# A change to a kernel

A Trainium2 kernel in raw Bass for eight cores. Each change is traced through the code before it is run; then its result is given, and at the end why.

## The inputs

From the reference program:

~~~python
kernel_name = 'mk_prb_d1_jaxref_1024_896dfb'
def setup_inputs(seed: int = 0):
    np.random.seed(seed)
    _w = jnp.asarray
    def _L0_attn_setup():
        import jax, jax.numpy as jnp
        import numpy as np
        D_MODEL = 1024
        B, S = (4, 4096)
        def _linear_scan(x_scan, a):
            def combine(l, r):
                al, xl = l
                ar, xr = r
                return (al * ar, ar * xl + xr)
            _, h = jax.lax.associative_scan(combine, (a, x_scan), axis=1)
            return h
        key = jax.random.key(seed)
        ks = jax.random.split(key, 4)
        scale = 1.0 / np.sqrt(D_MODEL)
        return {'x': jax.random.normal(ks[0], (B, S, D_MODEL), dtype=jnp.float32), 'Wg': jax.random.normal(ks[1], (D_MODEL, D_MODEL), dtype=jnp.float32) * scale, 'bg': jnp.zeros((D_MODEL,), dtype=jnp.float32), 'Wv': jax.random.normal(ks[2], (D_MODEL, D_MODEL), dtype=jnp.float32) * scale, 'bv': jnp.zeros((D_MODEL,), dtype=jnp.float32), 'Wd': jax.random.normal(ks[3], (D_MODEL, D_MODEL), dtype=jnp.float32) * scale, 'bd': jnp.ones((D_MODEL,), dtype=jnp.float32)}
    _L0_attn_in = _L0_attn_setup()
    def _L0_ffn_setup():
        import jax, jax.numpy as jnp
        import numpy as np
        HIDDEN = 1024
        INNER = 4096
        def _weight_quant(w):
            scale = 1.0 / jnp.clip(jnp.mean(jnp.abs(w)), 1e-05)
            wq = jnp.clip(jnp.round(w * scale), -1.0, 1.0) / scale
            return w + jax.lax.stop_gradient(wq - w)
        def _act_quant(x):
            scale = 127.0 / jnp.clip(jnp.max(jnp.abs(x), axis=-1, keepdims=True), 1e-05)
            xq = jnp.clip(jnp.round(x * scale), -128.0, 127.0) / scale
            return x + jax.lax.stop_gradient(xq - x)
        def _bitlinear(x, w):
            return jnp.einsum('bsi,oi->bso', _act_quant(x), _weight_quant(w))
        key = jax.random.key(seed)
        k0, k1, k2, k3 = jax.random.split(key, 4)
        x = jax.random.normal(k0, (4, 2048, HIDDEN), dtype=jnp.float32)
        w_gate = jax.random.normal(k1, (INNER, HIDDEN), dtype=jnp.float32) / np.sqrt(HIDDEN)
        w_up = jax.random.normal(k2, (INNER, HIDDEN), dtype=jnp.float32) / np.sqrt(HIDDEN)
        w_down = jax.random.normal(k3, (HIDDEN, INNER), dtype=jnp.float32) / np.sqrt(INNER)
        return {'x': x, 'w_gate': w_gate, 'w_up': w_up, 'w_down': w_down}
    _L0_ffn_in = _L0_ffn_setup()
    _d = {
        "L0_attn_x": _L0_attn_in["x"],
        "L0_attn_Wg": _L0_attn_in["Wg"],
        "L0_attn_bg": _L0_attn_in["bg"],
        "L0_attn_Wv": _L0_attn_in["Wv"],
        "L0_attn_bv": _L0_attn_in["bv"],
        "L0_attn_Wd": _L0_attn_in["Wd"],
        "L0_attn_bd": _L0_attn_in["bd"],
        "L0_ffn_w_gate": _L0_ffn_in["w_gate"],
        "L0_ffn_w_up": _L0_ffn_in["w_up"],
        "L0_ffn_w_down": _L0_ffn_in["w_down"],
    }
    _x0 = _d["L0_attn_x"]
    _d["L0_attn_x"] = jax.random.normal(jax.random.fold_in(jax.random.key(seed), 1), (8, 4096, 1024), dtype=_x0.dtype)
    del _x0
    return _d
~~~

## The kernel

This version passes the check below.

~~~python
import numpy as np
import concourse.bass as bass
import concourse.mybir as mybir
from concourse.bass_utils import run_bass_kernel_spmd
from contextlib import ExitStack
F32 = mybir.dt.float32
BF16 = mybir.dt.bfloat16
FP8 = mybir.dt.float8e4
I32 = mybir.dt.int32
AF = mybir.ActivationFunctionType
OP = mybir.AluOpType
AX = mybir.AxisListType
MAGIC = 12582912.0
RSQRT_SEED = 1597463007.0
T_TOK = 4096
D = 1024
INNER = 4096
TB = 512
NB = T_TOK // TB
NT = T_TOK // 128
EPS = 1e-5
SB0 = 16512
A0 = SB0
B0 = A0 + 32768
C0 = B0 + 32768
D0 = C0 + 32768
E0 = D0 + 65536
class Sem:
    def __init__(self, name):
        self.name = name
        self.h = None
        self.n = 0
class Line:
    def __init__(self, sem):
        self.sem = sem
        self.code = []
        self.passed = {}
    def need(self, toks):
        for tok in toks:
            if tok is None:
                continue
            sem, val = tok
            if self.passed.get(sem.name, 0) < val:
                self.passed[sem.name] = val
                self.code.append(lambda e, _s=sem, _v=val: e.wait_ge(_s.h, _v))
    def do(self, build, *toks):
        self.need(toks)
        sem = self.sem
        sem.n += 1
        self.code.append(lambda e, _b=build, _s=sem: _b(e).then_inc(_s.h, 1))
        return (sem, sem.n)
    def plain(self, build, *toks):
        self.need(toks)
        self.code.append(lambda e, _b=build: _b(e))
    def dma(self, sem, build, *toks):
        self.need(toks)
        sem.n += 16
        self.code.append(lambda e, _b=build, _s=sem: _b(e).then_inc(_s.h, 16))
        return (sem, sem.n)
    def run(self, e):
        for f in self.code:
            f(e)
def build_program():
    nc = bass.Bass("TRN2", target_bir_lowering=False)
    d_x = nc.dram_tensor("x", [T_TOK, D], F32, kind="ExternalInput").ap()
    d_xT = nc.dram_tensor("xT", [NB, 8, 128, TB], F32, kind="ExternalInput").ap()
    d_wa = nc.dram_tensor("wattn", [24, 128, 1024], F32, kind="ExternalInput").ap()
    d_w = [nc.dram_tensor(n, [16, 128, 2048], F32, kind="ExternalInput").ap()
           for n in ("wgate", "wup", "wdown")]
    d_bias = nc.dram_tensor("biasT", [128, 24], F32, kind="ExternalInput").ap()
    d_cst = nc.dram_tensor("consts", [128, 4], F32, kind="ExternalInput").ap()
    d_idf = nc.dram_tensor("identf", [128, 128], F32, kind="ExternalInput").ap()
    d_ones = nc.dram_tensor("ones", [128, 128], F32, kind="ExternalInput").ap()
    d_out = nc.dram_tensor("out", [NB, 8, 128, TB], F32, kind="ExternalOutput").ap()
    d_hT = nc.dram_tensor("scr_hT", [NB, 8, 128, TB], F32, kind="Internal").ap()
    es = ExitStack()
    def at(name, shape, dt, off):
        return nc.alloc_sbuf_tensor_at(name, shape, dt, offset=off)
    with es:
        Wq = [at("Wgq", [128, 16384 * 2], FP8, A0), at("Wuq", [128, 16384 * 2], FP8, B0),
              at("Wdq", [128, 16384 * 2], FP8, C0)]
        wa_stage = [at(f"wast{j}", [128, 1024], F32, C0 + j * 4096) for j in range(8)]
        wq_stage = [at(f"wqst{j}", [128, 2048], F32, C0 + j * 8192) for j in range(4)]
        wq_stage16 = [at(f"wqsh{j}", [128, 2048], BF16, C0 + j * 8192) for j in range(4)]
        wd_stage = [at(f"wdst{j}", [128, 2048], F32, D0 + 32768 + j * 8192) for j in range(4)]
        wd_stage16 = [at(f"wdsh{j}", [128, 2048], BF16, D0 + 32768 + j * 8192) for j in range(4)]
        Wa = at("Wa", [128, 24 * 1024], BF16, D0)
        xnT = [at(f"xnT{j}", [128, 8, TB], BF16, D0 + 49152 + j * 8192) for j in range(2)]
        qT = [at(f"qT{j}", [128, 32, TB], BF16, D0 + j * 32768) for j in range(2)]
        o = E0
        xs_off = [o, o + 4096]
        o += 8192
        tr = [at(f"tr{j}", [128, 1024], BF16, o + j * 2048) for j in range(3)]
        o += 6144
        xqT_off = o
        xqT = [at(f"xqT{j}", [128, 8, 128], BF16, o + j * 2048) for j in range(2)]
        o += 4096
        hx = [at(f"hx{j}", [128, TB], F32, o + j * 2048) for j in range(4)]
        xt = hx[2:4]
        o += 8192
        bc_off = o
        bc = at("bc", [128, TB], F32, o)
        o += 2048
        H_off = o
        H = at("H", [128, INNER], F32, o)
        o += 16384
        xin = [at("xin0", [128, D], F32, xs_off[0]), at("xin1", [128, D], F32, xs_off[1]),
               at("xin2", [128, D], F32, H_off + 8192), at("xin3", [128, D], F32, H_off + 12288)]
        sg = [at("sg0", [128, TB], F32, H_off), at("sg1", [128, TB], F32, H_off + 2048)]
        th = [at("th0", [128, TB], F32, H_off + 4096), at("th1", [128, TB], F32, xqT_off + 2048)]
        sd = [at("sd0", [128, TB], F32, H_off + 6144), at("sd1", [128, TB], F32, bc_off)]
        sm = {"o": o}
        def small(name, cols, dt=F32):
            t = at(name, [128, cols], dt, sm["o"])
            sm["o"] += -(-cols * 4 // 32) * 32
            return t
        idf = small("idf", 128)
        ones = small("ones_sb", 128)
        diag = small("diag", 128)
        bias = small("bias", 24)
        cst = small("cst", 4)
        carry = small("carry", 8)
        mv = at("mv", [128, NT, 2], F32, sm["o"])
        sm["o"] += NT * 8
        rstd = small("rstd", NT)
        bn = at("bn", [128, 4, 12], F32, sm["o"])
        sm["o"] += 192
        ve = small("ve", 4)
        n1 = small("n1", 4)
        n2 = small("n2", 4)
        acc = small("acc", 48)
        wsc = small("wsc", 24)
        dx = small("dx", 4)
        q_s = small("q_s", 16)
        dpall = small("dpall", NT)
        assert sm["o"] <= 229344, sm["o"]
        pb = [nc.alloc_psum_tensor(f"pb{j}", [128, 512], F32) for j in range(8)]
        sems = {}
        def sem(name):
            s = Sem(name)
            s.h = es.enter_context(nc.semaphore(name))
            sems[name] = s
            return s
        G = sem("G")
        pe, dve, act = Line(sem("PE_s")), Line(sem("DVE_s")), Line(sem("ACT_s"))
        sp, pool = Line(None), Line(None)
        XL = [sem(f"XL{j}") for j in range(4)]
        WL = [sem(f"WL{j}") for j in range(8)]
        UL = [sem(f"UL{j}") for j in range(4)]
        DL = [sem(f"DL{j}") for j in range(4)]
        TR = [sem(f"TR{j}") for j in range(3)]
        HS = [sem(f"HS{j}") for j in range(4)]
        HL = [sem(f"HL{j}") for j in range(2)]
        XT = [sem(f"XT{j}") for j in range(2)]
        OS = [sem(f"OS{j}") for j in range(2)]
        C_MAGIC = cst[:, 0:1]
        C_NMAGIC1 = cst[:, 1:2]
        for dst, src in ((cst, d_cst), (bias, d_bias), (idf, d_idf), (ones, d_ones)):
            pool.dma(G, lambda e, o=dst, i=src: e.dma_start(out=o[:], in_=i))
        consts_in = (G, G.n)
        ring = {"n": 0, "free": [None, None, None]}
        def turn(fill, out_ap, *out_free):
            j = ring["n"] % 3
            ring["n"] += 1
            full = fill(tr[j], ring["free"][j])
            tok = sp.dma(TR[j], lambda e, o=out_ap, i=tr[j]: e.dma_start_transpose(o, i[:]),
                         full, *out_free)
            ring["free"][j] = tok
            return tok
        x_free = [None] * 4
        x_full = {}
        xnT_full = {}
        xnT_free = {}
        def load_x(i, j):
            x_full[i] = sp.dma(XL[j], lambda e, o=xin[j], i_=d_x[i * 128:(i + 1) * 128, :]:
                               e.dma_start(out=o[:], in_=i_), x_free[j])
        bn_done = {}
        def stats(i, j):
            t = i % 4
            a = dve.do(lambda e, o=bn[:, t, 0:6], i_=xin[j][:, 0:512]: e.bn_stats(o, i_), x_full[i])
            b = dve.do(lambda e, o=bn[:, t, 6:12], i_=xin[j][:, 512:1024]: e.bn_stats(o, i_))
            bn_done[i] = dve.do(lambda e, o=mv[:, i, :], i_=bn[:, t, :]: e.bn_aggr(o, i_), a, b)
        rstd_done = {}
        def newton(b):
            var4 = mv[:, 4 * b:4 * b + 4, 1]
            y = rstd[:, 4 * b:4 * b + 4]
            yi = y.bitcast(I32)
            t = dve.do(lambda e: e.tensor_scalar(ve[:], var4, EPS, None, OP.add), bn_done[4 * b + 3])
            t = dve.do(lambda e: e.tensor_scalar(n1[:].bitcast(I32), ve[:].bitcast(I32), 1, None, OP.logical_shift_right), t)
            t = dve.do(lambda e: e.tensor_scalar(yi, n1[:].bitcast(I32), -1.0, RSQRT_SEED, OP.mult, OP.add), t)
            for _ in range(3):
                t = dve.do(lambda e: e.tensor_tensor(n1[:], y, y, OP.mult), t)
                t = dve.do(lambda e: e.scalar_tensor_tensor(n2[:], n1[:], -0.5, ve[:], OP.mult, OP.mult), t)
                t = dve.do(lambda e: e.scalar_tensor_tensor(y, n2[:], 1.5, y, OP.add, OP.mult), t)
            rstd_done[b] = t
        def norm(i, j):
            b, t = divmod(i, 4)
            def fill(tile, free):
                tok = dve.do(lambda e, o=tile, i_=xin[j], m=mv[:, i, 0:1], r=rstd[:, i:i + 1]:
                             e.tensor_scalar(o[:], i_[:], m, r, OP.subtract, OP.mult),
                             rstd_done[b], free)
                x_free[j] = tok
                return tok
            tok = turn(fill, xnT[b % 2][:, :, t * 128:(t + 1) * 128], xnT_free.get(b - 2))
            xnT_full.setdefault(b, []).append(tok)
        wa_full = {}
        wa_free = {}
        wa_cast = {}
        def load_wa(t):
            wa_full[t] = sp.dma(WL[t % 8], lambda e, o=wa_stage[t % 8], i_=d_wa[t]:
                                e.dma_start(out=o[:], in_=i_), wa_free.get(t - 8))
        def cast_wa(t):
            m, mat = divmod(t, 3)
            dst, src = Wa[:, t * 1024:(t + 1) * 1024], wa_stage[t % 8]
            if mat == 0 or (mat == 2 and m % 2):
                tok = act.do(lambda e: e.activation(dst, src[:], AF.Copy, bias=0.0, scale=1.0), wa_full[t])
            else:
                tok = dve.do(lambda e: e.tensor_copy(dst, src[:]), wa_full[t])
            wa_free[t] = tok
            wa_cast[t] = tok
        visits = [(0, 0, u) for u in range(16)] + [(1, 0, u) for u in range(16)]
        visits += [(0, 1, u) for u in range(16)] + [(1, 1, u) for u in range(16)]
        visits += [(2, 0, u) for u in range(16)]
        n_c = len(visits)
        visits += [(2, 1, u) for u in range(16)]
        v_full = {}
        v_done = {}
        sc_done = {}
        wq_done = {0: {}, 1: {}, 2: {}}
        abs_done = {}
        def stage_of(v):
            return (wq_stage[v % 4], wq_stage16[v % 4], UL[v % 4]) if v < n_c else \
                (wd_stage[v % 4], wd_stage16[v % 4], DL[v % 4])
        def load_visit(v, *toks):
            mat, _, u = visits[v]
            buf, _, s = stage_of(v)
            free = v_done.get(v - 4) if v != n_c and (v < n_c or v >= n_c + 4) else None
            v_full[v] = sp.dma(s, lambda e: e.dma_start(out=buf[:], in_=d_w[mat][u]), free, *toks)
        def visit(v):
            mat, second, u = visits[v]
            buf, half, _ = stage_of(v)
            c = 8 * mat
            if not second:
                tok = act.do(lambda e, a=acc[:, mat * 16 + u:mat * 16 + u + 1]:
                             e.activation(buf[:], buf[:], AF.Abs, bias=0.0, scale=1.0, accum_out=a), v_full[v])
                v_done[v] = tok
                abs_done[mat] = tok
                return
            dst = Wq[mat][:, u * 2048:(u + 1) * 2048]
            if u % 2 == 0:
                tok = dve.do(lambda e, s=wsc[:, c + 3:c + 4]:
                             e.tensor_scalar(dst, buf[:], s, None, OP.is_lt, saturate=False),
                             v_full[v], sc_done[mat])
                tok = dve.do(lambda e, s=wsc[:, c + 2:c + 3]:
                             e.scalar_tensor_tensor(dst, buf[:], s, dst, OP.is_gt, OP.subtract, saturate=False), tok)
            else:
                tok = act.do(lambda e, s=wsc[:, c:c + 1]:
                             e.activation(buf[:], buf[:], AF.Identity, bias=C_MAGIC, scale=s),
                             v_full[v], sc_done[mat])
                tok = act.do(lambda e: e.activation(half[:], buf[:], AF.Relu, bias=C_NMAGIC1, scale=1.0), tok)
                tok = dve.do(lambda e: e.tensor_scalar(dst, half[:], 2.0, -1.0, OP.min, OP.add, saturate=False), tok)
            v_done[v] = tok
            wq_done[mat][u] = tok
        misc_free = {"t": None}
        def mean_sum(mat):
            return dve.do(lambda e, o=wsc[:, 8 * mat + 5:8 * mat + 6], i=acc[:, mat * 16:mat * 16 + 16]:
                          e.tensor_reduce(o, i, AX.X, OP.add), abs_done[mat])
        def mean_bcast(mat, tok):
            return pe.do(lambda e, r=wsc[:, 8 * mat + 5:8 * mat + 6]:
                         e.matmul(pb[7][:, 0:1], ones[:], r, start=True, stop=True), tok, misc_free["t"])
        def mean_scales(mat, tok):
            c = 8 * mat
            col = [wsc[:, c + k:c + k + 1] for k in range(6)]
            t = dve.do(lambda e: e.tensor_scalar(col[4], pb[7][:, 0:1], 1.0 / (D * INNER), EPS, OP.mult, OP.max), tok)
            misc_free["t"] = t
            t = dve.do(lambda e: e.reciprocal(col[0], col[4]), t)
            t = dve.do(lambda e: e.reciprocal(col[1], col[0]), t)
            t = dve.do(lambda e: e.tensor_scalar(col[2], col[1], 0.5, None, OP.mult), t)
            sc_done[mat] = dve.do(lambda e: e.tensor_scalar(col[3], col[1], -0.5, None, OP.mult), t)
        xq_full = {}
        xq_scale = {}
        xqT_free = {}
        def ffn_x1(i):
            j = i % 2
            x = xin[j]
            s = [q_s[:, k:k + 1] for k in range(4)]
            t = dve.do(lambda e, m=mv[:, i, 0:1], r=rstd[:, i:i + 1]:
                       e.tensor_scalar(x[:], x[:], m, r, OP.subtract, OP.mult), x_full[i])
            t = dve.do(lambda e: e.tensor_reduce(s[0], x[:], AX.X, OP.max, apply_absolute_value=True), t)
            t = dve.do(lambda e: e.tensor_scalar(s[1], s[0], EPS, None, OP.max), t)
            t2 = dve.do(lambda e: e.reciprocal(s[2], s[1]), t)
            ts = dve.do(lambda e: e.tensor_scalar(s[3], s[2], 127.0, None, OP.mult), t2)
            xq_scale[i] = dve.do(lambda e, o=dx[:, 2 * j:2 * j + 1], w=wsc[:, 1:2]:
                                 e.tensor_scalar(o, s[1], 1.0 / 127.0, w, OP.mult, OP.mult),
                                 sc_done[0], silu_done.get(i - 2))
            xq_scale[i] = dve.do(lambda e, o=dx[:, 2 * j + 1:2 * j + 2], w=wsc[:, 9:10]:
                                 e.tensor_scalar(o, s[1], 1.0 / 127.0, w, OP.mult, OP.mult), sc_done[1])
            xq_round[i] = act.do(lambda e: e.activation(x[:], x[:], AF.Identity, bias=C_MAGIC, scale=s[3]), ts)
        xq_round = {}
        silu_done = {}
        def ffn_x2(i):
            j = i % 2
            def fill(tile, free):
                tok = dve.do(lambda e, o=tile: e.tensor_scalar(o[:], xin[j][:], -MAGIC, None, OP.add),
                             xq_round[i], free)
                x_free[j] = tok
                return tok
            xq_full[i] = turn(fill, xqT[j][:], xqT_free.get(i - 2) if i > 1 else scan_done.get(63))
        load_x_order = [(0, j) for j in range(4)]
        for i, j in load_x_order:
            load_x(j, j)
        n_wa = {"n": 0}
        def load_wa_to(n):
            while n_wa["n"] < min(n, 24):
                load_wa(n_wa["n"])
                n_wa["n"] += 1
        load_wa_to(8)
        dve.need([consts_in])
        act.need([consts_in])
        pe.need([consts_in])
        t0 = dve.do(lambda e: e.memset(carry[:], 0.0))
        carry_tok = [t0] * 8
        for j in range(4):
            stats(j, j)
        newton(0)
        for j in range(4):
            norm(j, j)
        for t in range(6):
            cast_wa(t)
        bank_free = [None] * 8
        h_free = [None] * 4
        h_stored = {}
        scan_done = {}
        step_rel = {}
        nv = {"load": 0, "done": 0}
        def loads_to(n):
            while nv["load"] < min(n, n_c):
                v = nv["load"]
                load_visit(v, *([wa_free[16 + 2 * v], wa_free[17 + 2 * v]] if v < 4 else []))
                nv["load"] += 1
        def visits_to(n):
            while nv["done"] < min(n, n_c):
                loads_to(nv["done"] + 1)
                visit(nv["done"])
                nv["done"] += 1
                loads_to(nv["done"] + 4)
        mean_tok = {}
        for b in range(NB):
            for m in range(8):
                s = 8 * b + m
                base = 3 * (s % 2)
                if b == 0:
                    load_wa_to(8 + 3 * (m + 1))
                if m == 0 and b + 1 < NB:
                    for j in range(4):
                        load_x(4 * (b + 1) + j, j)
                if b == NB - 1 and m == 0:
                    load_x(0, 0)
                    load_x(1, 1)
                toks = []
                for mat in range(3):
                    t = 3 * m + mat
                    bank = pb[base + mat]
                    pe.need([bank_free[base + mat]])
                    if m == 0 and mat == 0:
                        pe.need(xnT_full[b])
                    if b == 0:
                        pe.need([wa_cast[t]])
                    for k in range(8):
                        def mm(e, l=Wa[:, t * 1024 + k * 128:t * 1024 + (k + 1) * 128],
                               r=xnT[b % 2][:, k, :], o=bank[:], k=k):
                            return e.matmul(o, l, r, start=(k == 0), stop=(k == 7))
                        if k < 7:
                            pe.plain(mm)
                        else:
                            toks.append(pe.do(mm))
                if m == 7:
                    xnT_free[b] = toks[2]
                p = s % 2
                fr = scan_done.get(s - 2)
                a1 = act.do(lambda e, o=sg[p], i=pb[base], c=bias[:, m:m + 1]:
                            e.activation(o[:], i[:], AF.Sigmoid, bias=c, scale=1.0), toks[0], fr)
                a2 = act.do(lambda e, o=th[p], i=pb[base + 1], c=bias[:, 8 + m:9 + m]:
                            e.activation(o[:], i[:], AF.Tanh, bias=c, scale=1.0), toks[1])
                a3 = act.do(lambda e, o=sd[p], i=pb[base + 2], c=bias[:, 16 + m:17 + m]:
                            e.activation(o[:], i[:], AF.Sigmoid, bias=c, scale=1.0), toks[2])
                bank_free[base], bank_free[base + 1], bank_free[base + 2] = a1, a2, a3
                a4 = act.do(lambda e, o=sd[p]: e.activation(o[:], o[:], AF.Copy, bias=0.001, scale=0.998), a3)
                hj = s % 4
                d1 = dve.do(lambda e, o=sg[p], i=th[p]: e.tensor_tensor(o[:], o[:], i[:], OP.mult), a2)
                d2 = dve.do(lambda e, o=hx[hj], a=sd[p], i=sg[p], c=carry[:, m:m + 1]:
                            e.tensor_tensor_scan(o[:], a[:], i[:], c, OP.mult, OP.add),
                            a4, d1, h_free[hj], carry_tok[m])
                scan_done[s] = d2
                carry_tok[m] = dve.do(lambda e, o=carry[:, m:m + 1], i=hx[hj][:, TB - 1:TB]:
                                      e.tensor_copy(o, i), d2)
                h_free[hj] = h_stored[(b, m)] = sp.dma(
                    HS[hj], lambda e, o=d_hT[b, m], i=hx[hj]: e.dma_start(out=o, in_=i[:]), d2)
                h_free[hj] = h_stored[(b, m)]
                if b == 0 and m < 6:
                    for t in range(3 * (m + 2), 3 * (m + 3)):
                        cast_wa(t)
                if b + 1 < NB:
                    if 1 <= m <= 4:
                        stats(4 * (b + 1) + m - 1, m - 1)
                    if m == 5:
                        newton(b + 1)
                        norm(4 * (b + 1), 0)
                        norm(4 * (b + 1) + 1, 1)
                    if m == 6:
                        norm(4 * (b + 1) + 2, 2)
                        norm(4 * (b + 1) + 3, 3)
                if s == 7:
                    loads_to(4)
                if s >= 8:
                    visits_to((s - 7) * 64 // 54)
                for mat in (0, 1):
                    if mat in abs_done and mat not in mean_tok and nv["done"] >= 16 * (mat + 1):
                        mean_tok[mat] = [s, mean_sum(mat), None]
                    if mat in mean_tok and mat not in sc_done and s == mean_tok[mat][0] + 1:
                        mean_scales(mat, mean_bcast(mat, mean_tok[mat][1]))
                if s == 62:
                    ffn_x1(0)
                if s == 63:
                    ffn_x2(0)
        visits_to(64)
        attn_done = (pe.sem, pe.sem.n)
        h_w = {}
        q_done = {}
        stt_done = {}
        qT_full = {}
        down_done = {}
        ev_done = {}
        bc_tok = {"full": None, "free": None}
        dp_done = {}
        last_scan = scan_done[63]
        def quant_scales(i):
            s = [q_s[:, 4 + k:5 + k] for k in range(8)]
            t = dve.do(lambda e: e.tensor_reduce(s[2], H[:, 3072:4096], AX.X, OP.max, apply_absolute_value=True),
                       stt_done[(i, 7)])
            t = dve.do(lambda e: e.tensor_reduce(s[3], q_s[:, 4:7], AX.X, OP.max), t)
            t = dve.do(lambda e: e.tensor_scalar(s[4], s[3], EPS, None, OP.max), t)
            t2 = dve.do(lambda e: e.reciprocal(s[5], s[4]), t)
            t2 = dve.do(lambda e: e.tensor_scalar(s[6], s[5], 127.0, None, OP.mult), t2)
            dp_done[i] = dve.do(lambda e, o=dpall[:, i:i + 1], w=wsc[:, 17:18]:
                                e.tensor_scalar(o, s[4], 1.0 / 127.0, None, OP.mult), t)
            return t2
        def quant_round(i, pc, tok):
            hp = H[:, pc * 1024:(pc + 1) * 1024]
            q_done[(i, pc, 0)] = act.do(lambda e: e.activation(hp, hp, AF.Identity, bias=C_MAGIC, scale=q_s[:, 10:11]),
                                        tok)
        def quant_turn(i, pc):
            b, t = divmod(i, 4)
            hp = H[:, pc * 1024:(pc + 1) * 1024]
            def fill(tile, free):
                tok = dve.do(lambda e, o=tile: e.tensor_scalar(o[:], hp, -MAGIC, None, OP.add),
                             q_done[(i, pc, 0)], free)
                q_done[(i, pc, 1)] = tok
                return tok
            free = down_done.get((b - 2, 7)) if b >= 2 else (attn_done if b == 0 else v_done[n_c + 15])
            more = [v_done[n_c + k] for k in range(12, 16)] if b == 1 else []
            tok = turn(fill, qT[b % 2][:, pc * 8:(pc + 1) * 8, t * 128:(t + 1) * 128], free, *more)
            qT_full.setdefault(b, []).append(tok)
        def down_scale(i):
            t = dve.do(lambda e, c=dpall[:, i:i + 1], w=wsc[:, 17:18]:
                       e.tensor_scalar(diag[:], idf[:], c, w, OP.mult, OP.mult), dp_done[i], sc_done[2], misc_mm["t"])
            k = i % 4
            misc_mm["t"] = pe.do(lambda e, o=pb[7][:, k * 128:(k + 1) * 128]:
                                 e.matmul(o, ones[:], diag[:], start=True, stop=True), t, misc_free["t"])
            if k == 3:
                bc_tok["full"] = act.do(lambda e: e.activation(bc[:], pb[7][:], AF.Copy, bias=0.0, scale=1.0),
                                        misc_mm["t"], bc_tok["free"])
                misc_free["t"] = bc_tok["full"]
        misc_mm = {"t": None}
        gcount = {"load": 0, "done": 0}
        hx_full = {}
        hx_free = [h_stored[(7, 4)], h_stored[(7, 5)]]
        xt_free = [h_stored[(7, 6)], h_stored[(7, 7)]]
        def load_hx(g):
            b, m = divmod(g, 8)
            j = g % 2
            t1 = sp.dma(HL[j], lambda e: e.dma_start(out=hx[j][:], in_=d_hT[b, m]), hx_free[j], h_stored[(b, m)])
            t2 = sp.dma(XT[j], lambda e: e.dma_start(out=xt[j][:], in_=d_xT[b, m]), xt_free[j])
            hx_full[g] = (t1, t2)
        def down(g, bank):
            b, m = divmod(g, 8)
            j = g % 2
            pe.need([bank_free[bank]])
            if m == 0:
                pe.need(qT_full[b])
            if g < 8:
                pe.need([wq_done[2][2 * m], wq_done[2][2 * m + 1]])
            for c in range(32):
                def mm(e, l=Wq[2][:, (m * 32 + c) * 128:(m * 32 + c + 1) * 128], r=qT[b % 2][:, c, :],
                       o=pb[bank][:], c=c):
                    return e.matmul(o, l, r, start=(c == 0), stop=(c == 31))
                if c < 31:
                    pe.plain(mm)
                else:
                    down_done[(b, m)] = pe.do(mm)
            a = dve.do(lambda e: e.tensor_tensor(hx[j][:], hx[j][:], xt[j][:], OP.add), *hx_full[g])
            t = dve.do(lambda e: e.tensor_tensor(xt[j][:], pb[bank][:], bc[:], OP.mult),
                       down_done[(b, m)], bc_tok["full"], a)
            bank_free[bank] = t
            bc_tok["free"] = t
            t = dve.do(lambda e: e.tensor_tensor(hx[j][:], hx[j][:], xt[j][:], OP.add), t)
            xt_free[j] = t
            hx_free[j] = sp.dma(OS[j], lambda e: e.dma_start(out=d_out[b, m], in_=hx[j][:]), t)
            if g + 2 < 64:
                load_hx(g + 2)
        load_hx(0)
        load_hx(1)
        place = {}
        for g in range(64):
            b, m = divmod(g, 8)
            if b == 0:
                place[(5 * 8 + 1 + 3 * m)] = g
            elif b < 6:
                place[(4 * (b + 1) + m // 2) * 8 + 3 + 4 * (m % 2)] = g
            elif b == 6 and m < 6:
                place[(28 + m // 2) * 8 + 3 + 4 * (m % 2)] = g
        wv = {"load": n_c, "done": n_c}
        pair = 0
        qtok = None
        for i in range(NT):
            if i + 2 < NT:
                load_x(i + 2, i % 2)
            for s in range(8):
                sl = 8 * i + s
                pg, pu = 2 * (sl % 3), 2 * (sl % 3) + 1
                for mat, bank in ((0, pg), (1, pu)):
                    pe.need([bank_free[bank]])
                    if s == 0 and mat == 0:
                        pe.need([xq_full[i]])
                    if i == 0:
                        pe.need([wq_done[mat][2 * s], wq_done[mat][2 * s + 1]])
                    for k in range(8):
                        def mm(e, l=xqT[i % 2][:, k, :], r=Wq[mat][:, (s * 8 + k) * 512:(s * 8 + k + 1) * 512],
                               o=pb[bank][:], k=k):
                            return e.matmul(o, l, r, start=(k == 0), stop=(k == 7))
                        if k < 7:
                            pe.plain(mm)
                        else:
                            tok = pe.do(mm)
                    if mat == 0:
                        g_tok = tok
                    else:
                        u_tok = tok
                if s == 7:
                    xqT_free[i] = u_tok
                if i > 0 and s == 0:
                    quant_round(i - 1, 0, qtok)
                    quant_round(i - 1, 1, None)
                    quant_turn(i - 1, 0)
                    quant_turn(i - 1, 1)
                if i > 0 and s == 1:
                    quant_round(i - 1, 2, None)
                    quant_turn(i - 1, 2)
                if i > 0 and s == 2:
                    quant_round(i - 1, 3, None)
                    quant_turn(i - 1, 3)
                hs = H[:, s * 512:(s + 1) * 512]
                free = q_done[(i - 1, s // 2, 1)] if i > 0 else last_scan
                a = act.do(lambda e, o=hs, p=pb[pg], c=dx[:, 2 * (i % 2):2 * (i % 2) + 1]:
                           e.activation(o, p[:], AF.Silu, bias=0.0, scale=c), g_tok, free, xq_scale[i])
                bank_free[pg] = a
                if s == 7:
                    silu_done[i] = a
                t = dve.do(lambda e, o=hs, p=pb[pu], c=dx[:, 2 * (i % 2) + 1:2 * (i % 2) + 2]:
                           e.scalar_tensor_tensor(o, p[:], c, o, OP.mult, OP.mult), a, u_tok)
                bank_free[pu] = t
                stt_done[(i, s)] = t
                if s == 4:
                    dve.do(lambda e: e.tensor_reduce(q_s[:, 4:5], H[:, 0:2048], AX.X, OP.max,
                                                     apply_absolute_value=True), stt_done[(i, 3)])
                if s == 6:
                    dve.do(lambda e: e.tensor_reduce(q_s[:, 5:6], H[:, 2048:3072], AX.X, OP.max,
                                                     apply_absolute_value=True), stt_done[(i, 5)])
                if s == 7:
                    qtok = quant_scales(i)
                if i + 1 < NT and s == 2:
                    ffn_x1(i + 1)
                if i + 1 < NT and s == 3:
                    ffn_x2(i + 1)
                if i < 2:
                    visits_to(64 + sl + 1)
                if sl == 17:
                    mw = mean_sum(2)
                if sl == 18:
                    mean_scales(2, mean_bcast(2, mw))
                    for v in range(n_c, n_c + 4):
                        load_visit(v, attn_done)
                if 20 <= sl < 36:
                    v = n_c + sl - 20
                    visit(v)
                    if v + 4 < n_c + 16:
                        load_visit(v + 4)
                if i > 0 and i < 5 and s == 7 and i >= 4:
                    for k in range(4):
                        down_scale(k)
                if i >= 5 and s == 0:
                    pass
                if i >= 5 and s == 3:
                    down_scale(i - 1)
                if sl in place:
                    down(place[sl], 6)
        i = NT - 1
        quant_round(i, 0, qtok)
        for pc in range(1, 4):
            quant_round(i, pc, None)
        for pc in range(4):
            quant_turn(i, pc)
        down(54, 6)
        down(55, 0)
        down_scale(i)
        for m in range(8):
            down(56 + m, (1, 2, 3, 4, 5, 6, 0, 1)[m])
        for j in range(2):
            sp.need([(OS[j], OS[j].n)])
        block = es.enter_context(nc.Block())
        @block.sync
        def _(e):
            sp.run(e)
        @block.gpsimd
        def _(e):
            pool.run(e)
        @block.vector
        def _(e):
            dve.run(e)
        @block.scalar
        def _(e):
            act.run(e)
        @block.tensor
        def _(e):
            pe.run(e)
    return nc
_NC_CACHE = {}
def kernel(L0_attn_x, L0_attn_Wg, L0_attn_bg, L0_attn_Wv, L0_attn_bv,
           L0_attn_Wd, L0_attn_bd, L0_ffn_w_gate, L0_ffn_w_up, L0_ffn_w_down):
    f = np.float32
    x = np.ascontiguousarray(np.asarray(L0_attn_x, dtype=f))
    B = x.shape[0]
    wa = np.stack([np.asarray(w, f).reshape(8, 128, 8, 128) for w in (L0_attn_Wg, L0_attn_Wv, L0_attn_Wd)])
    wa = np.ascontiguousarray(wa.transpose(3, 0, 2, 1, 4)).reshape(24, 128, 1024)
    bias = np.concatenate([np.asarray(v, f).reshape(8, 128).T for v in (L0_attn_bg, L0_attn_bv, L0_attn_bd)], axis=1)
    def gate_up(w):
        w = np.asarray(w, f).reshape(8, 512, 2, 4, 128)
        return np.ascontiguousarray(w.transpose(0, 2, 4, 3, 1)).reshape(16, 128, 2048)
    wd = np.asarray(L0_ffn_w_down, f).reshape(8, 128, 2, 16, 128)
    wd = np.ascontiguousarray(wd.transpose(0, 2, 4, 3, 1)).reshape(16, 128, 2048)
    cst = np.zeros((128, 4), f)
    cst[:, 0] = MAGIC
    cst[:, 1] = -(MAGIC - 1.0)
    common = dict(wattn=wa, wgate=gate_up(L0_ffn_w_gate), wup=gate_up(L0_ffn_w_up), wdown=wd,
                  biasT=np.ascontiguousarray(bias), consts=cst, identf=np.eye(128, dtype=f),
                  ones=np.ones((128, 128), f))
    if "nc" not in _NC_CACHE:
        _NC_CACHE["nc"] = build_program()
    nc = _NC_CACHE["nc"]
    in_maps = []
    for b in range(B):
        xT = np.ascontiguousarray(x[b].reshape(NB, TB, 8, 128).transpose(0, 2, 3, 1))
        in_maps.append(dict(x=np.ascontiguousarray(x[b]), xT=xT, **common))
    res = run_bass_kernel_spmd(nc, in_maps, core_ids=list(range(B)))
    outs = [np.asarray(r["out"], f).transpose(0, 3, 1, 2).reshape(T_TOK, D) for r in res.results]
    return np.stack(outs, axis=0)
~~~

## The check

Each version is built for the chip and then run in the instruction-level simulator with its race detector on. The run must end, and the outputs must be finite and agree with the reference within bounds. A version can fail by a data race, a semaphore race, a deadlock, NaN or inf, wrong values, a read of memory that it has not written, or a refusal by the build. The simulator fills memory that was never written with NaN and refuses most reads of bytes that still belong to an earlier tile.

## Change 1, to the kernel above

~~~diff
--- before.py
+++ after.py
@@ -69,9 +69,9 @@
            for n in ("wgate", "wup", "wdown")]
     d_bias = nc.dram_tensor("biasT", [128, 24], F32, kind="ExternalInput").ap()
     d_cst = nc.dram_tensor("consts", [128, 4], F32, kind="ExternalInput").ap()
-    d_idf = nc.dram_tensor("identf", [128, 128], F32, kind="ExternalInput").ap()
     d_ones = nc.dram_tensor("ones", [128, 128], F32, kind="ExternalInput").ap()
     d_out = nc.dram_tensor("out", [NB, 8, 128, TB], F32, kind="ExternalOutput").ap()
+    d_dp = nc.dram_tensor("scr_dp", [NB, 4, 128], F32, kind="Internal").ap()
     d_hT = nc.dram_tensor("scr_hT", [NB, 8, 128, TB], F32, kind="Internal").ap()
     es = ExitStack()
     def at(name, shape, dt, off):
@@ -114,9 +114,8 @@
             t = at(name, [128, cols], dt, sm["o"])
             sm["o"] += -(-cols * 4 // 32) * 32
             return t
-        idf = small("idf", 128)
         ones = small("ones_sb", 128)
-        diag = small("diag", 128)
+        dps = small("dps", NT)
         bias = small("bias", 24)
         cst = small("cst", 4)
         carry = small("carry", 8)
@@ -153,10 +152,11 @@
         HL = [sem(f"HL{j}") for j in range(2)]
         XT = [sem(f"XT{j}") for j in range(2)]
         OS = [sem(f"OS{j}") for j in range(2)]
+        DP, BC = sem("DP"), sem("BC")
         C_MAGIC = cst[:, 0:1]
         C_NMAGIC1 = cst[:, 1:2]
-        for dst, src in ((cst, d_cst), (bias, d_bias), (idf, d_idf), (ones, d_ones)):
-            pool.dma(G, lambda e, o=dst, i=src: e.dma_start(out=o[:], in_=i))
+        for dst, src in ((cst, d_cst), (bias, d_bias), (ones, d_ones)):
+            act.dma(G, lambda e, o=dst, i=src: e.dma_start(out=o[:], in_=i))
         consts_in = (G, G.n)
         ring = {"n": 0, "free": [None, None, None]}
         def turn(fill, out_ap, *out_free):
@@ -315,7 +315,6 @@
                 load_wa(n_wa["n"])
                 n_wa["n"] += 1
         load_wa_to(8)
-        dve.need([consts_in])
         act.need([consts_in])
         pe.need([consts_in])
         t0 = dve.do(lambda e: e.memset(carry[:], 0.0))
@@ -351,12 +350,9 @@
                 base = 3 * (s % 2)
                 if b == 0:
                     load_wa_to(8 + 3 * (m + 1))
-                if m == 0 and b + 1 < NB:
+                if b == 0 and m == 1:
                     for j in range(4):
-                        load_x(4 * (b + 1) + j, j)
-                if b == NB - 1 and m == 0:
-                    load_x(0, 0)
-                    load_x(1, 1)
+                        load_x(4 + j, j)
                 toks = []
                 for mat in range(3):
                     t = 3 * m + mat
@@ -400,16 +396,22 @@
                 if b == 0 and m < 6:
                     for t in range(3 * (m + 2), 3 * (m + 3)):
                         cast_wa(t)
-                if b + 1 < NB:
-                    if 1 <= m <= 4:
-                        stats(4 * (b + 1) + m - 1, m - 1)
-                    if m == 5:
-                        newton(b + 1)
-                        norm(4 * (b + 1), 0)
-                        norm(4 * (b + 1) + 1, 1)
-                    if m == 6:
-                        norm(4 * (b + 1) + 2, 2)
-                        norm(4 * (b + 1) + 3, 3)
+                n, late = b + 1, 3 if b == 0 else 0
+                if n < NB:
+                    if m - late in (0, 1):
+                        for j in (2 * (m - late), 2 * (m - late) + 1):
+                            stats(4 * n + j, j)
+                    if m - late == 2:
+                        newton(n)
+                    if m - late in (2, 3):
+                        for j in (2 * (m - late) - 4, 2 * (m - late) - 3):
+                            norm(4 * n + j, j)
+                if m - late == 4 and b + 2 < NB:
+                    for j in range(4):
+                        load_x(4 * (b + 2) + j, j)
+                if m == 4 and b + 2 == NB:
+                    load_x(0, 0)
+                    load_x(1, 1)
                 if s == 7:
                     loads_to(4)
                 if s >= 8:
@@ -419,9 +421,9 @@
                         mean_tok[mat] = [s, mean_sum(mat), None]
                     if mat in mean_tok and mat not in sc_done and s == mean_tok[mat][0] + 1:
                         mean_scales(mat, mean_bcast(mat, mean_tok[mat][1]))
-                if s == 62:
+                if s == 58:
                     ffn_x1(0)
-                if s == 63:
+                if s == 59:
                     ffn_x2(0)
         visits_to(64)
         attn_done = (pe.sem, pe.sem.n)
@@ -461,17 +463,13 @@
             more = [v_done[n_c + k] for k in range(12, 16)] if b == 1 else []
             tok = turn(fill, qT[b % 2][:, pc * 8:(pc + 1) * 8, t * 128:(t + 1) * 128], free, *more)
             qT_full.setdefault(b, []).append(tok)
-        def down_scale(i):
-            t = dve.do(lambda e, c=dpall[:, i:i + 1], w=wsc[:, 17:18]:
-                       e.tensor_scalar(diag[:], idf[:], c, w, OP.mult, OP.mult), dp_done[i], sc_done[2], misc_mm["t"])
-            k = i % 4
-            misc_mm["t"] = pe.do(lambda e, o=pb[7][:, k * 128:(k + 1) * 128]:
-                                 e.matmul(o, ones[:], diag[:], start=True, stop=True), t, misc_free["t"])
-            if k == 3:
-                bc_tok["full"] = act.do(lambda e: e.activation(bc[:], pb[7][:], AF.Copy, bias=0.0, scale=1.0),
-                                        misc_mm["t"], bc_tok["free"])
-                misc_free["t"] = bc_tok["full"]
-        misc_mm = {"t": None}
+        def down_scale(b):
+            cols = slice(4 * b, 4 * b + 4)
+            t = dve.do(lambda e, w=wsc[:, 17:18]: e.tensor_scalar(dps[:, cols], dpall[:, cols], w, None, OP.mult),
+                       dp_done[4 * b + 3], sc_done[2])
+            t = sp.dma(DP, lambda e: e.dma_start(out=d_dp[b].rearrange("t p -> p t"), in_=dps[:, cols], allow_slow_non_contiguous=True), t)
+            row = d_dp[b].rearrange("(o t) p -> o (t p)", o=1).to_broadcast([128, TB])
+            bc_tok["full"] = sp.dma(BC, lambda e: e.dma_start(out=bc[:], in_=row), t, bc_tok["free"], last_scan)
         gcount = {"load": 0, "done": 0}
         hx_full = {}
         hx_free = [h_stored[(7, 4)], h_stored[(7, 5)]]
@@ -595,13 +593,10 @@
                     visit(v)
                     if v + 4 < n_c + 16:
                         load_visit(v + 4)
-                if i > 0 and i < 5 and s == 7 and i >= 4:
-                    for k in range(4):
-                        down_scale(k)
-                if i >= 5 and s == 0:
-                    pass
-                if i >= 5 and s == 3:
-                    down_scale(i - 1)
+                if i == 4 and s == 7:
+                    down_scale(0)
+                if i >= 8 and i % 4 == 0 and s == 0:
+                    down_scale(i // 4 - 1)
                 if sl in place:
                     down(place[sl], 6)
         i = NT - 1
@@ -612,7 +607,7 @@
             quant_turn(i, pc)
         down(54, 6)
         down(55, 0)
-        down_scale(i)
+        down_scale(NB - 1)
         for m in range(8):
             down(56 + m, (1, 2, 3, 4, 5, 6, 0, 1)[m])
         for j in range(2):
@@ -652,8 +647,7 @@
     cst[:, 0] = MAGIC
     cst[:, 1] = -(MAGIC - 1.0)
     common = dict(wattn=wa, wgate=gate_up(L0_ffn_w_gate), wup=gate_up(L0_ffn_w_up), wdown=wd,
-                  biasT=np.ascontiguousarray(bias), consts=cst, identf=np.eye(128, dtype=f),
-                  ones=np.ones((128, 128), f))
+                  biasT=np.ascontiguousarray(bias), consts=cst, ones=np.ones((128, 128), f))
     if "nc" not in _NC_CACHE:
         _NC_CACHE["nc"] = build_program()
     nc = _NC_CACHE["nc"]
~~~

### Trace

1. Hunks in order.
- `d_idf` goes; DRAM scratch `d_dp` [8, 4, 128] fp32 is added.
- `idf`, `diag` go; `dps` [128, 32] is added.
- Semaphores `DP`, `BC` are added; three constant loads move from `pool` to `act`, `G` ends at 48.
- `dve.need([consts_in])` is removed.
- The `load_x` calls at m == 0 become one group at b == 0, m == 1.
- `stats`, `newton`, `norm` are re-timed with `late`; loads for block b+2 at `m - late == 4`; `load_x(0, 0)`, `load_x(1, 1)` at s = 52.
- `ffn_x1(0)`, `ffn_x2(0)` move from s = 62, 63 to s = 58, 59 (`xin[0]`, `q_s`, `dx`, `xqT[0]`, `TR`).
- `down_scale(b)` becomes a DVE multiply into `dps`, a store to `d_dp[b]`, a broadcast load into `bc`.
- Call sites: i = 4, s = 7; i = 8, 12, …, 28, s = 0; `down_scale(7)` in the tail. The host drops `identf`.

2. Constants. Does DVE read `cst`, `bias` or `ones` without the removed wait? `C_MAGIC`, `C_NMAGIC1` and `bias` appear only in `act.do`, `ones` only in `mean_bcast` on PE. The DVE's constant was `idf`, now gone. ACT issues the three DMAs, then `act.need([consts_in])` waits `G >= 48`, the full total; PE waits the same. Closed by those two lines.

3. x loads, by hand.
- b = 0, late = 3: loads of x4..7 at m = 1 wait `x_free[j]` from the initial `norm(j, j)`. Stats at m = 3, 4; `newton(1)` and norm 4, 5 at m = 5; norm 6, 7 at m = 6; loads x8..11 at m = 7, waiting the new `x_free`.
- b = 1, late = 0: stats 8..11 at m = 0, 1, newton and norm at m = 2, 3, loads x12..15 at m = 4. The transposes into `xnT[0]` wait `xnT_free.get(0)`, set at s = 7.
- b = 5: loads x28..31 at m = 4. b = 6: norm 28..31 at m = 2, 3, waiting `xnT_free.get(5)`; at m = 4, `b + 2 == NB` loads x0, x1 behind `x_free[0]`, `x_free[1]`.
- `XL[j]` has one DMA in flight, since each load waits on the norm that consumed the previous one. Every `x_full` key exists before its `stats`.

4. Scales needed at s = 58. `ffn_x1(0)` indexes `sc_done[0]` and `sc_done[1]`. Visits done: (s−7)·64//54 gives 16 at s = 21 and 33 at s = 35 (32 at s = 34: 27·64//54 = 32). So `sc_done[0]` is set at s = 22 and `sc_done[1]` at s = 35. Both exist; `silu_done.get(-2)` is None. `mv[:, 0]` and `rstd[:, 0]` still hold block 0's values.

5. `ffn_x2(0)` at s = 59. The line is `turn(fill, xqT[j][:], xqT_free.get(i - 2) if i > 1 else scan_done.get(63))`. At s = 59 `scan_done` holds keys 0..59, so `.get(63)` returns None and `need` skips it. At s = 63 it returned a token. Does the lost wait guard bytes of `xqT[0]`? Layout: `xqT[0]` is `xqT_off` + 0..2047 (8·128·2 = 2048 bytes), `xqT[1]` is `xqT_off` + 2048..4095. `th1` sits at `xqT_off + 2048`; `th0`, `sg`, `sd0` sit in `H`, `sd1` at `bc_off`. Only `xqT[1]` is aliased. `xqT[0]` has no earlier user. `ffn_x2(1)` runs at i = 0, s = 3, after the attention loop, where `scan_done.get(63)` is real and covers `d1` of s = 63, the last read of `th[1]`. The suspicion closes on the offset of `th1`.

6. Neighbours of the moved calls. The fill waits `xq_round[0]` and the ring's `free`; `xin[0]` at `xs_off[0]` is aliased by nothing. `load_x(2, 0)` waits `x_free[0]`. Cycle on SP? The transpose at s = 59 waits a DVE fill that waits ACT's round, which waits `ts`, all emitted earlier. Every token refers to an earlier emitted instruction, so no cycle can form. `xin2`/`xin3` in `H` are last read at s = 51, before `last_scan` on DVE.

7. `down_scale(b)`, DVE part. It reads `dpall[:, 4b:4b+4]`, waiting `dp_done[4 * b + 3]`; the three earlier columns are written by earlier DVE instructions with lower counts of the same semaphore, and the DVE queue is strict FIFO per the Trainium skill's PSUM page. Keys: b = 0 at i = 4 needs `dp_done[3]`; b = 1 at i = 8, s = 0 needs `dp_done[7]`, set at i = 7, s = 7; b = 7 needs `dp_done[31]`. `sc_done[2]` is set at sl = 18. Each b writes its own `dps` columns once. `cols` and `row` are per-call locals, so the lambdas bind correctly.

8. The two DMAs. The store writes `d_dp[b][t, p] = dps[p, 4b+t]`: 128 partitions × 4 single-element runs, 32 per engine at k = 16, far below the descriptor limit. The SBUF side keeps partitions in dim 0. `row` reads index t·128+p, the token order of `qT[..., t * 128:(t + 1) * 128]`, the same value as the old ones·diag product. The Trainium skill's DMA page states that a source may repeat and that a DMA reading what another wrote needs the completion wait; the broadcast waits `t` = (`DP`, 16·(b+1)). Destination elements are named once. Whether `allow_slow_non_contiguous` and `to_broadcast` are accepted here, the Trainium skill does not say.

9. Semaphores `DP`, `BC`. SP waits `DP >= 16(b+1)` before it issues broadcast b, hence before store b+1: one in flight. Broadcast b+1 waits `bc_tok["free"]`, a DVE read that itself waited `BC >= 16(b+1)`. No wait can be met by mixed increments.

10. `bc` lifetime. Does a broadcast overwrite `bc` before a block's last read? Placement: b = 0 at sl 41, 44, …, 62, after `down_scale(0)` at sl 39 and before sl 64. b = 1 at sl 67..95 (i = 8..11), next overwrite at sl 96. b = 5 at i = 24..27. b = 6: scale at sl 224, g = 48..53 at i = 28..30, then `down(54)`, `down(55)`, then `down_scale(7)`. Each `free` token is the block's eighth read. First write: `bc` aliases `sd1`, last read by the scan at s = 63, covered by `last_scan`. In `down`, the multiply waits `bc_tok["full"]`.

11. Removed block. `misc_mm`, the PE writes to `pb[7]` and the ACT copy go. `pb[7]` is left to `mean_bcast`, ordered by `misc_free["t"]` from `mean_scales`. The removed ACT and PE waits guarded only `diag`, `pb[7]`, `bc`. SBUF shrinks by 896 bytes.

12. Weighing. No unordered pair, unmet wait or wrong index was found. The riskiest new access is the broadcast into `bc`, closed by `t, bc_tok["free"], last_scan`; the lost `scan_done.get(63)` wait concerns `xqT[0]`, which nothing aliases. The residual risk is a build refusal of the two new DMA forms. The version should pass.

Verdict before the run: it passes the check (chance of passing: 80 in 100).

### Result

The version failed with a data race.

~~~text
RaceCondition: Single-core race (core 0)
WRITE(hx3_83) without proper synchronization with prior op READ(hx3_83) which is DVE instruction #497, but this WRITE is only synchronized with DVE instructions through #496. The current op is SDMA packets on HWDGE queue of SP (qSPDynamicHW) engines 0,1,2,3,4,5,6,7,8,9,10,11,12,13,14,15 (#228 on engine 0).
Prior Instruction I-2427 : DVE TensorCopy out=[dt.float32@carry_100_set+7:[[8, 128], [1, 1]]] in=[dt.float32@hx3_83_set+511:[[512, 128], [1, 1]]]  update:S[DVE_s]++1
Current Instruction I-530 :  SP DMACopy out=[dt.float32@hx3_83_set:[[512, 128], [1, 512]]] in=[dt.float32@xT_set+65536:[[512, 128], [1, 512]]] queue=qSPDynamicHW mode=Copy oob_is_err=True cce_op=AluOpType.bypass single_packet=False ant_dge_precooked=True  update:S[XT1]+=16
~~~

## Trying a fix

The message names a WRITE of `hx3` by an SP DMA raising `XT1`, which is `load_hx(1)` filling `xt[1]`, an alias of `hx[3]`. The earlier READ is DVE #497, the copy of column 511 into `carry` column 7, at s = 63. The load waits `h_stored[(7, 7)]`, but that store waits only `d2`, DVE #496, one instruction before the copy. At s = 63 the old `ffn_x2(0)` made SP wait for a DVE fill emitted after the copy. Moving it to `s == 59` removed that incidental order; trace step 5 examined only `xqT`. A repair has to order SP's reuse of `hx` after both readers. The store is the place: waiting `carry_tok[m]` makes each `h_stored` token cover the scan, the copy and the store, for all four buffers.

~~~diff
--- before.py
+++ after.py
@@ -392,5 +392,5 @@
                                       e.tensor_copy(o, i), d2)
                 h_free[hj] = h_stored[(b, m)] = sp.dma(
-                    HS[hj], lambda e, o=d_hT[b, m], i=hx[hj]: e.dma_start(out=o, in_=i[:]), d2)
+                    HS[hj], lambda e, o=d_hT[b, m], i=hx[hj]: e.dma_start(out=o, in_=i[:]), carry_tok[m])
                 h_free[hj] = h_stored[(b, m)]
                 if b == 0 and m < 6:
~~~

SP now waits for the carry copy, which itself follows `d2`, before issuing the store, so `load_hx(1)` is ordered after DVE #497. The copy waits for nothing that SP emits later, so no cycle arises; no buffer or count changes. The remaining risk is a fault behind this one, chiefly in the `d_dp` store and broadcast, whose waits on `DP`, `bc_tok["free"]` and `last_scan` appear complete. Passing is likely. Chance of passing: 88 in 100.

The patched version passed the check.

The run confirms that the patched store removes the race and that the new `d_dp` store and the broadcast into `bc` build and run without a report; it was not run on a chip. The patch cures the fault and keeps the whole change. It gives up the overlap of each store with its carry copy. `sp.need([carry_tok[7]])` before `load_hx(1)` would be a narrower place to mend.

## Why change 1 failed

The rule comes from the Trainium skill's "Trainium Architecture — The Big Picture": engines run in parallel and are ordered only through semaphores. A write that reuses a buffer therefore has to be ordered after every reader of the buffer, in this kernel by its free token or by another wait that its queue has already passed. The readers here are the store and the carry copy.

The waits on `d2` also stand in the passing kernel. What protected them was `full` in the `turn` of `ffn_x2(0)`, which SP waited for before it came to `load_hx`.

By the code only the checker objects: `carry[:, 7]` is never read after s = 63, and a read cannot damage the loaded data (chip not run).

The trace in hindsight. Step 5 is right about `xqT[0]` but stopped too early: "The suspicion closes on the offset of `th1`." It treated `scan_done.get(63)` as the only wait lost in the move. That token, the scan `d2` just before the copy, would not have covered the copy anyway. The wait that mattered was `full` in `turn`.

Step 6 looked at what the moved calls wait on and, of the SP instructions that used to follow them, named only `load_x(2, 0)`. No step visited `load_hx(0)`, `load_hx(1)` or `xt_free`. Listing the readers of `hx[3]` at s = 63 against `xt_free = [h_stored[(7, 6)], h_stored[(7, 7)]]` would have shown one reader uncovered. The patched version closes that gap in the store itself.

Step 12's "No unordered pair" is false. The counts in steps 4, 8, 10 and 11 hold on recount. The build refusal that step 12 left as the residual risk did not occur.

To carry over. When a call that makes a queue wait on another engine is moved or removed, list the instructions that followed it on that queue. Check that each one is still ordered after every earlier access to the bytes it overwrites, and after the writes of the bytes it reads, by its own waits or by waits that remain before it on that queue.
